# A change to a kernel

A Trainium2 kernel in raw Bass for eight cores. Each change is traced through the code before it is run; then its result is given, and at the end why.

## The inputs

The reference program's inputs, by name, type and shape, before any split over the cores:

~~~text
L0_attn_x: float32 [8, 256, 128]
L0_attn_W_q: float32 [128, 128]
L0_attn_W_k: float32 [128, 128]
L0_attn_W_v: float32 [128, 128]
L0_ffn_Wr1: float32 [128, 64]
L0_ffn_br1: float32 [64]
L0_ffn_ln_scale: float32 [64]
L0_ffn_ln_bias: float32 [64]
L0_ffn_Wr2: float32 [64, 8]
L0_ffn_br2: float32 [8]
L0_ffn_W1: float32 [8, 128, 1024]
L0_ffn_b1: float32 [8, 1024]
L0_ffn_W2: float32 [8, 512, 128]
L0_ffn_b2: float32 [8, 128]
L1_attn_conv1_w: float32 [512, 1, 5]
L1_attn_conv1_b: float32 [512]
L1_attn_conv2_w: float32 [128, 4, 5]
L1_attn_conv2_b: float32 [128]
L1_attn_ln0_g: float32 [128]
L1_attn_ln0_b: float32 [128]
L1_attn_Wq: float32 [4, 128, 128]
L1_attn_bq: float32 [4, 128]
L1_attn_Wk: float32 [4, 128, 128]
L1_attn_bk: float32 [4, 128]
L1_attn_Wv: float32 [4, 128, 128]
L1_attn_bv: float32 [4, 128]
L1_attn_lnA_g: float32 [4, 128]
L1_attn_lnA_b: float32 [4, 128]
L1_attn_W1: float32 [128, 512]
L1_attn_b1: float32 [512]
L1_attn_W2: float32 [512, 128]
L1_attn_b2: float32 [128]
L1_attn_ln2_g: float32 [128]
L1_attn_ln2_b: float32 [128]
L1_ffn_w1_w: float32 [512, 128]
L1_ffn_w1_s: float32 [512]
L1_ffn_w2_w: float32 [512, 128]
L1_ffn_w2_s: float32 [512]
L1_ffn_h1_w: float32 [512, 512]
L1_ffn_h1_s: float32 [512]
L1_ffn_h2_w: float32 [512, 512]
L1_ffn_h2_s: float32 [512]
L1_ffn_w3_w: float32 [128, 512]
L1_ffn_w3_s: float32 [128]
~~~

## The kernel

This version passes the check below. Parts that the changes do not touch are left out, as marked.

~~~python
from contextlib import ExitStack
import numpy as np
import concourse.bass as bass
from concourse import mybir
F32 = mybir.dt.float32
F32R = mybir.dt.float32r
ALU = mybir.AluOpType
ACT = mybir.ActivationFunctionType
AX = mybir.AxisListType
P = 128
CORES, N, D = 8, 256, 128
T = N // P
E, F = 8, 512
FC = F // P
R = D // 2
L = 4
HEADS = 16
HD = D // HEADS
TAPS, PAD = 5, 2
J = 4
STEPS = E * FC
W1SETS = 3
SLOTS = 5
# ... lines 24 to 29 left out
C1_PE, C1_VEC, C1_POOL = (0, 3), 1, 2
GELU_ORDER = (1, 0, 2, 3)
PE2 = [(0, 0), (0, 1), (0, 2), (3, 0), (3, 1), (3, 2)]
VEC2 = [(1, 2), (1, 3), (1, 4), (0, 3), (0, 4), (2, 2), (2, 3), (2, 4), (3, 3), (3, 4)]
# ... lines 34 to 40 stand in the diff
        for name, width in parts:
            self.at[name] = slice(self.n, self.n + width)
            self.n += width
    def __getitem__(self, name):
# ... lines 45 to 51 stand in the diff
TERN_CUTS = TERN["w3"].start // TERN_CUT
LATE = Cols(("c1_w", J * TAPS), ("c2_w", J * TAPS), ("c1_b", J), ("c2_b", 1), ("f_b1", FC), ("w1_s", FC), ("w2_s", FC),
            ("h1_s", FC), ("h2_s", FC), ("gain", L + 1), ("shift", L + 1), ("bq", L), ("swap", P), ("head", HEADS),
            ("head21", HEADS), ("headmask", D), ("cos_t", T * D), ("sin_t", T * D), ("cosF", N), ("sinF", N),
            ("ln2_g", D), ("ln2_b", D), ("w3_s", D))
ATT = Cols(*[(f"{i}{w}", n) for i in range(L) for w, n in (("kv", 2 * D), ("q", D), ("qsw", D))], ("f_w1", F), ("f_w2", F))
ROWS = Cols(("kv", L * 2 * D), ("f_b2", D))
class Steps:
    def __init__(self, sem, *steps):
        self.sem, self.first, self.n = sem, {}, 0
        for name, count in steps:
            assert name not in self.first
            self.first[name] = self.n
            self.n += count
    def after(self, name, k=0):
        return self.first[name] + k + 1
# ... lines 68 to 77 left out
def norm_steps(before=(), ends=("apply",), order=abreast):
# ... lines 79 to 83 left out
def build(nc, a, out):
    ctx = ExitStack()
    with ctx:
        def sb(name, shape, dt=F32):
            return ctx.enter_context(nc.sbuf_tensor(name, shape, dt))
        def sem(name):
            return ctx.enter_context(nc.semaphore(name))
        bank = [ctx.enter_context(nc.psum_tensor(f"bank{i}", [P, 512], F32)) for i in range(8)]
        first = sb("first", [P, FIRST.n])
        second = sb("second", [P, SECOND.n])
        router = sb("router", [P, ROUTER.n])
# ... lines 95 to 99 left out
        ident = second[:, SECOND["ident"]]
        x_t = second[:, SECOND["x_t"]].rearrange("p (t d) -> p t d", t=T)
        def col(name, k=0):
            at = LATE[name].start + k
            return late[:, at:at + 1]
        def tokens(v):
            return v.rearrange("p (t d) -> p t d", t=T)
        def tile(t):
# ... lines 108 to 114 stand in the diff
        offset = sb("offset", [P, 1])
        st = sb("st", [P, T, 6])
        mv = sb("mv", [P, T, 2])
# ... lines 118 to 124 left out
        kv_t = sb("kv_t", [P, T, D])
        sum_t = sb("sum_t", [P, T, D])
        x1_t = sb("x1_t", [P, T, D])
# ... lines 128 to 146 stand in the diff
        w1lo = sb("w1lo", [P, W1SETS, 2 * F], F32R)
        g = sb("g", [P, 2, N])
        p = sb("p", [P, 2, FC, N])
        acc = sb("acc", [P, T, D])
# ... lines 151 to 161 left out
        def in_slots(slot, *shape):
            at, size = slot * EXPERT.n, int(np.prod(shape))
# ... lines 164 to 185 left out
        ffh, h2, u, o_t = p[:, 0], p[:, 1], g, acc
# ... lines 187 to 191 left out
        tlo = sb("tlo", [P, TERN["w3"].start], F32R)
        first_got, second_got, router_got = sem("first_got"), sem("second_got"), sem("router_got")
        expert_got = [sem(f"expert_got{e}") for e in range(E)]
# ... lines 195 to 201 stand in the diff
        mix_pe = Steps(sem("mix_pe"), ("k", T), ("q", T), ("v", T), ("mean", 1), ("T", T))
        mix_act = Steps(sem("mix_act"), ("k2", T), ("k", T), ("q2", T), ("x1hi", T), ("x1F", T))
        mix_vec = Steps(sem("mix_vec"), ("clipk", 1), ("clipq", 1), ("kv", T), ("q", T),
                        *norm_steps(before=("gated", "sum")), ("x1lo", T))
# ... lines 206 to 217 stand in the diff
        x2_vec = Steps(sem("x2_vec"), *norm_steps())
        x2_pool = Steps(sem("x2_pool"), ("rstd", T), ("x2b", 1))
        tern_hi, tern_lo = sem("tern_hi"), sem("tern_lo")
        pool2 = [at for j in GELU_ORDER for at in POOL2.get(j, ())]
        conv_pe = Steps(sem("conv_pe"), ("T", T), ("tap1", len(C1_PE)), ("sum", T), *handed_pe(0))
        conv_act = Steps(sem("conv_act"), ("x2F", T), ("tap", TAPS),
                         *[x for j in GELU_ORDER for x in ((f"gelu{j}", 1), *((f"tap{at}", 1) for at in POOL2.get(j, ())))],
                         *handed_act(0))
        conv_vec = Steps(sem("conv_vec"), ("tap1", TAPS), ("q_bias", 1), ("tap2", len(VEC2)), ("both", 1), ("q_bias_sw", 1),
                         *norm_steps(before=("sum",), ends=("apply", "kv"), order=tile0_first))
        conv_pool = Steps(sem("conv_pool"), ("tap1", TAPS - 1), ("tap2", len(pool2) - 1), ("rstd", T))
        att_pe = [Steps(sem(f"att_pe{i}"), ("q", T), ("kmean", 1), ("kvm", 1), ("den", T), ("o0", 1), ("h_t0", 1), ("o1", 1),
                        ("h_t1", 1), *handed_pe(i + 1)) for i in range(L)]
        att_act = [Steps(sem(f"att_act{i}"), ("q0", 1), ("qsw0", 1), ("q1", 1), ("qp1", 1), ("qsw1", 1), ("hF0", 1), ("hF1", 1),
                         *handed_act(i + 1)) for i in range(L)]
        att_vec = [Steps(sem(f"att_vec{i}"), ("k0", 3), ("k1", 3), ("kmh", 1), ("q0", 2), ("qc1", 1), ("kvm", 1), ("qs1", 1),
                         ("den", 1), ("z", 1), *norm_steps(before=("oz", "sum"), order=tile0_first,
                                                           ends=("apply", "kv") if i + 1 < L else ("apply",))) for i in range(L)]
        att_pool = [Steps(sem(f"att_pool{i}"), ("kr0", 1), ("qp0", 1), ("rstd", T)) for i in range(L)]
        ffn_pe = Steps(sem("ffn_pe"), ("up", T * FC), ("down", T), ("T", T))
        ffn_act = Steps(sem("ffn_act"), ("gelu", T * FC))
# ... lines 239 to 241 left out
        ffn_vec = Steps(sem("ffn_vec"), *[(f"{n}{t}", 1) for n, t in ffn_order])
        ffn_pool = Steps(sem("ffn_pool"), ("irstd", T), ("orstd", T))
        ter_pe = Steps(sem("ter_pe"), ("gu", FC), ("h1", FC), ("h2", FC), ("y", T))
        behind = [(n, c) for c in range(FC + 1) for n, c in ((0, c), (1, c - 1)) if 0 <= c < FC]
        ter_act = Steps(sem("ter_act"), ("x3hi", T), *[(("silu", "hAhi")[n] + str(c), 1) for n, c in behind], ("h1", FC), ("h2", FC))
        ter_vec = Steps(sem("ter_vec"), ("x3lo", T), *[(("h", "hAlo")[n] + str(c), 1) for n, c in behind],
                        *[(f"{n}{c}", 1) for c in range(FC) for n in ("hBhi", "hBlo")], *norm_steps(order=in_turn))
        ter_pool = Steps(sem("ter_pool"), ("rstd", T))
        block = ctx.enter_context(nc.Block())
        def norm_parts(dve, steps, src, eps, ready=None, tag=""):
            def stats(t):
                if ready:
                    ready(t)
                nc.vector.bn_stats(st[:, t, :], src[t]).then_inc(steps.sem, 1)
            def aggr(t):
                dve.wait_ge(steps.sem, steps.after(f"{tag}stats{t}"))
# ... lines 258 to 262 left out
        def norm_apply(dve, steps, src, dst, power, t, tag=""):
            dve.wait_ge(power.sem, power.after(tag + "rstd", t))
            nc.vector.tensor_scalar(dst[:, t, :], src[t], mv[:, t, 0:1], rs[:, t:t + 1], ALU.subtract, ALU.mult).then_inc(steps.sem, 1)
        def normalise(dve, steps, src, dst, eps, power, before=(), ready=None, then=None, order=abreast):
            parts = (*before, *norm_parts(dve, steps, src, eps, ready).values())
# ... lines 268 to 277 left out
        def turn(pe, steps, src, dst, vec, name="apply", warm=None):
# ... lines 279 to 292 left out
        gate_bank, up_bank, route_bank = bank[4:6], bank[6:8], bank[2]
# ... lines 294 to 314 left out
        def _(sp):
# ... lines 316 to 327 left out
            for t in range(T):
                sp.wait_ge(ter_vec.sem, ter_vec.after(f"apply{t}"))
# ... lines 330 to 332 left out
        def _(pe):
            xF, wkv, wq = first[:, FIRST["xF"]], first[:, FIRST["wkv"]], second[:, SECOND["wq"]]
            pe.wait_ge(set_pool.sem, set_pool.after("mean_of"))
# ... lines 336 to 345 left out
            for t in range(T):
                pe.wait_ge(mix_vec.sem, mix_vec.after("kv", t))
                mm = nc.tensor.matmul(mean_bank[:, 0:D], mean_of[:], kv_t[:, t, :], start=(t == 0), stop=(t == T - 1))
            mm.then_inc(mix_pe.sem, 1)
            stay_warm(up_bank[1], 8)
            turn(pe, mix_pe, x1_t, x1_bank, mix_vec, warm=up_bank[1])
            def down(s):
# ... lines 353 to 355 left out
                if s == FC * (E - 1):
                    pe.wait_ge(route_vec.sem, route_vec.after("acc"))
                pe.wait_ge(moe_p, s + 1)
                at = EXPERT["w2"].start + j * D
                apart = e == E - 1
                for t in range(T):
                    mm = nc.tensor.matmul(y_bank[e][t], p[:, e % 2, j, tile(t)], expert[:, e % SLOTS, at:at + D],
                                          start=(j == 0 and (t == 0 or apart)), stop=(j == FC - 1 and (t == T - 1 or apart)))
                    if j == FC - 1:
# ... lines 365 to 385 stand in the diff
                for t in range(T):
                    mm = nc.tensor.transpose(route_bank[0:E, N + t * P:N + (t + 1) * P], wts[:, t, :], ident)
                mm.then_inc(route_pe.sem, 1)
            def route_bias():
                pe.wait_ge(route_act.sem, route_act.after("wT"))
# ... lines 391 to 397 stand in the diff
                hi, lo = w1hi[:, e % W1SETS], w1lo[:, e % W1SETS]
                if j == 0:
                    pe.wait_ge(w1_hi, 2 * e + 1)
# ... lines 401 to 422 left out
            def kv_weights(i):
                pe.wait_ge(set_pool.sem, set_pool.after("centred"))
                pe.wait_ge(kv_scaled, 2 * i + 1)
                nc.tensor.matmul(kv_w_bank[i][:, 0:2 * D], centred[:], gain_w[:, i, :], start=True, stop=True)
            def kv_biases(i):
                pe.wait_ge(kv_biased, i + 1)
                nc.tensor.matmul(kv_w_bank[i][:, 2 * D:4 * D], ones[:], shift_w[:, i, :], start=True, stop=True).then_inc(kv_made, 1)
            def early_kv(i, m, act, vec, between=None):
                for t in range(T):
                    pe.wait_ge(vec.sem, vec.after(f"sum{t}"))
                    nc.tensor.transpose(sum_turned[t], sum_t[:, t, :], ident).then_inc(m.sem, 1)
# ... lines 434 to 455 left out
            pe.wait_ge(set_pool.sem, set_pool.after("x2pad"))
            for n in range(len(C1_PE)):
                for k in range(TAPS):
                    mm = nc.tensor.matmul(conv_bank[n][:, 0:N], diag1[:, n * TAPS + k, :], x2F[:, k:k + N],
# ... lines 460 to 471 left out
            pe.wait_ge(conv_vec.sem, conv_vec.after("both"))
# ... lines 473 to 478 left out
            for i in range(L):
# ... lines 480 to 482 left out
                for t in range(T):
                    pe.wait_ge(was_act.sem, was_act.after(f"nF{t}"))
                    for n in range(2):
                        mm = nc.tensor.matmul(q_bank[t][:, tile(n)], q_w[:, i, tile(n)], nF[:, tile(t)], start=True, stop=True)
                    mm.then_inc(m.sem, 1)
                    pe.wait_ge(was_act.sem, was_act.after(f"k{t}"))
                    mm = nc.tensor.matmul(kmean, kg[:, t, :], mean_of[:, 0:1], start=(t == 0), stop=(t == T - 1))
# ... lines 490 to 528 left out
                        pe.wait_ge(ffn_act.sem, ffn_act.after("gelu", n - len(up1_bank)))
                    nc.tensor.matmul(up1_bank[n % len(up1_bank)][:, 0:P], fw1[:, c * P:(c + 1) * P], hF[:, tile(t)],
                                     start=True, stop=True).then_inc(ffn_pe.sem, 1)
            for t in range(T):
                nc.tensor.matmul(down_bank[t][:, 0:D], hF[:, tile(t)], ident, start=False, stop=False)
                for c in range(FC):
                    pe.wait_ge(ffn_act.sem, ffn_act.after("gelu", t * FC + c))
                    mm = nc.tensor.matmul(down_bank[t][:, 0:D], ffh[:, c, tile(t)], fw2[:, c, :], start=False, stop=(c == FC - 1))
# ... lines 537 to 549 left out
            for name, dst, hi, lo, got, n in (("h1", h1_bank, hAhi, hAlo, (ter_act, "hAhi"), "hAlo"),
# ... lines 551 to 560 left out
                for c in range(FC):
                    for k in range(FC - LAST_K, FC):
# ... lines 563 to 565 left out
                        mm = lo_product(dst[c][:, 0:N], tw(thi, name, k, c), lo[:, k, :], k == FC - 1)
                    mm.then_inc(ter_pe.sem, 1)
# ... lines 568 to 572 left out
            for t in range(T):
                for k in range(FC):
                    pe.wait_ge(ter_act.sem, ter_act.after("h2", k))
                    mm = nc.tensor.matmul(ty_bank[t][:, 0:D], h2[:, k, tile(t)], w3[:, k, :], start=False, stop=(k == FC - 1))
                mm.then_inc(ter_pe.sem, 1)
        @block.scalar
        def _(act):
            act.wait_ge(set_pool.sem, set_pool.after("warm"))
            nc.scalar.activation(warm[:, 1:2], warm[:, 0:1], ACT.Gelu_apprx_tanh)
            for n, (name, src) in enumerate((("k", k0_bank), ("q", q0_bank))):
# ... lines 583 to 586 left out
                if name == "k":
                    for t in range(T):
                        nc.scalar.copy(k_sb[:, t, :], k0_bank[t][:, 0:D]).then_inc(mix_act.sem, 1)
            def split_w1(e, part):
# ... lines 591 to 593 left out
                half = slice(F, 2 * F) if part == 0 else slice(0, F)
                nc.scalar.copy(w1hi[:, e % W1SETS, half], expert[:, e % SLOTS, EXPERT["w1"]][:, half]).then_inc(w1_hi, 1)
# ... lines 596 to 598 left out
            for t in range(T):
                act.wait_ge(mix_pe.sem, mix_pe.after("T", t))
                nc.scalar.copy(x1hi[:, tile(t)], x1_bank[t][:, tile(t)]).then_inc(mix_act.sem, 1)
            for t in range(T):
# ... lines 603 to 613 stand in the diff
            def split_tern(n):
                act.wait_ge(tern_got, 16)
                nc.scalar.copy(thi[:, tern_cut(n)], tern[:, tern_cut(n)]).then_inc(tern_hi, 1)
            def scaled_kv(i):
                act.wait_ge(att_got, 16)
                act.wait_ge(late_got, 16)
                act.wait_ge(moe_y, T * SLOTS)
                for dst, by in ((gain_w, "gain"), (shift_w, "shift")):
                    nc.scalar.mul(dst[:, i, :], att_w[:, ATT[f"{i}kv"]], col(by, i)).then_inc(kv_scaled, 1)
# ... lines 623 to 629 stand in the diff
                if s == 0:
                    act.wait_ge(router_got, 16)
                act.wait_ge(moe_gate, s + 1)
                if s >= 2:
                    act.wait_ge(moe_p, s - 1)
                at = ROUTER["e_b1"].start + e * 2 * FC + FC + j
                nc.scalar.activation(g[:, s % 2, :], gate_bank[s % 2][:, 0:N], ACT.Gelu_apprx_tanh,
                                     bias=router[:, at:at + 1]).then_inc(moe_gelu, 1)
                if e + 2 < E and j < 2:
                    split_w1(e + 2, j)
                if s in aside:
                    aside[s]()
            act.wait_ge(set_pool.sem, set_pool.after("warm"))
            nc.scalar.activation(warm[:, 1:2], warm[:, 0:1], ACT.Gelu)
            def keep_kv(i):
                act.wait_ge(kv_made, i + 1)
                nc.scalar.copy(kv_w[:, i, :], kv_w_bank[i][:]).then_inc(kv_kept, 1)
            def gained(i, t, src):
                return nc.scalar.activation(hF[:, tile(t)], src[:, tile(t)], ACT.Identity, scale=col("gain", i), bias=col("shift", i))
            def handed(i, m, pe, vec):
                if i < L:
                    for t in range(T):
                        act.wait_ge(pe.sem, pe.after("sumT", t))
                        nc.scalar.copy(sumF[:, t, :], sum_turned[t]).then_inc(m.sem, 1)
                if 1 <= i < L - 1:
                    keep_kv(i + 1)
                for t in range(T):
                    act.wait_ge(pe.sem, pe.after("hT", t))
                    if i < L:
                        nc.scalar.copy(nF[:, tile(t)], turn_bank[t][:, tile(t)]).then_inc(m.sem, 1)
# ... lines 660 to 666 left out
            for t in range(T):
                act.wait_ge(conv_pe.sem, conv_pe.after("T", t))
                nc.scalar.copy(x2F[:, PAD + t * P:PAD + (t + 1) * P], turn_bank[t][:, tile(t)]).then_inc(conv_act.sem, 1)
            act.wait_ge(late_got, 16)
            act.wait_ge(set_pool.sem, set_pool.after("x2pad"))
# ... lines 672 to 694 left out
            for i in range(L):
                m, pe = att_act[i], att_pe[i]
                was_act = att_act[i - 1] if i else conv_act
                for t in range(T):
                    act.wait_ge(pe.sem, pe.after("q", t))
                    for n, dst in enumerate((qg, qsg)):
                        nc.scalar.activation(dst[:, tile(t)], q_bank[t][:, tile(n)], ACT.Gelu,
                                             bias=q_bias[:, n * L + i:n * L + i + 1]).then_inc(m.sem, 1)
# ... lines 703 to 710 left out
            for n in range(T * FC):
                t, c = divmod(n, FC)
                act.wait_ge(ffn_pe.sem, ffn_pe.after("up", n))
                nc.scalar.activation(ffh[:, c, tile(t)], up1_bank[n % len(up1_bank)][:, 0:P], ACT.Gelu,
                                     bias=col("f_b1", c)).then_inc(ffn_act.sem, 1)
            nc.scalar.activation(warm[:, 2:3], warm[:, 0:1], ACT.Silu)
            for t in range(T):
                act.wait_ge(ffn_pe.sem, ffn_pe.after("T", t))
                nc.scalar.copy(x3hi[:, tile(t)], turn_bank[t][:, tile(t)]).then_inc(ter_act.sem, 1)
            for n, c in behind:
                if n == 0:
# ... lines 722 to 724 left out
                    nc.scalar.activation(u[:, c % 2, :], tgate_bank[c][:, 0:N], ACT.Silu, scale=col("w1_s", c)).then_inc(ter_act.sem, 1)
                else:
                    act.wait_ge(ter_vec.sem, ter_vec.after(f"h{c}"))
                    nc.scalar.copy(hAhi[:, c, :], ffh[:, c, :]).then_inc(ter_act.sem, 1)
            nc.scalar.activation(warm[:, 3:4], warm[:, 0:1], ACT.Gelu)
            for name, scale, src in (("h1", "h1_s", h1_bank), ("h2", "h2_s", h2_bank)):
                for c in range(FC):
# ... lines 732 to 734 left out
                    nc.scalar.activation(h2[:, c, :], src[c][:, 0:N], ACT.Gelu, scale=col(scale, c)).then_inc(ter_act.sem, 1)
        @block.vector
        def _(dve):
# ... lines 738 to 742 left out
            for t in range(T):
                dve.wait_ge(mix_act.sem, mix_act.after("k", t))
                dve.wait_ge(mix_pe.sem, mix_pe.after("v", t))
                nc.vector.scalar_tensor_tensor(out=kv_t[:, t, :], in0=v0_bank[t][:, 0:D], scalar=rn[:, 0, t:t + 1], in1=k_sb[:, t, :],
                                               op0=ALU.mult, op1=ALU.mult).then_inc(m.sem, 1)
            dve.wait_ge(mix_pool.sem, mix_pool.after("rq"))
            for t in range(T):
                nc.vector.tensor_scalar(q_t[:, t, :], q0_bank[t][:, 0:D], rn[:, 1, t:t + 1], None, ALU.mult).then_inc(m.sem, 1)
            dve.wait_ge(mix_pe.sem, mix_pe.after("mean"))
            sums = [sum_t[:, t, :] for t in range(T)]
            def gated(t):
                dve.wait_ge(m.sem, m.after("q", t))
                nc.vector.tensor_tensor(sums[t], q_t[:, t, :], mean_bank[:, 0:D], ALU.mult).then_inc(m.sem, 1)
            def with_x(t):
                dve.wait_ge(m.sem, m.after(f"gated{t}"))
                nc.vector.tensor_tensor(sums[t], sums[t], x_t[:, t, :], ALU.add).then_inc(m.sem, 1)
            def summed(t):
                dve.wait_ge(m.sem, m.after(f"sum{t}"))
            normalise(dve, m, sums, x1_t, 1e-5, mix_pool, (gated, with_x), summed)
            for t in range(T):
# ... lines 763 to 831 stand in the diff
                nc.vector.tensor_tensor(acc[:], tokens(route_bank[:, 0:N]), acc[:], ALU.add).then_inc(route_vec.sem, 1)
            def add_tile(e, t):
                n = ADDED.index(e)
                dve.wait_ge(moe_y, T * e + t + 1 if e == E - 1 else T * (READY[e] + 1))
                if n == 0:
                    after("weight")
                elif e == BIAS_AT:
                    after("acc")
                else:
                    dve.wait_ge(moe_acc, T * (n - 1) + t + 1)
                nc.vector.scalar_tensor_tensor(out=acc[:, t, :], in0=y_bank[e][t], scalar=wts[:, t, e:e + 1],
                                               in1=(x1_t if n == 0 else acc)[:, t, :], op0=ALU.mult, op1=ALU.add).then_inc(moe_acc, 1)
            def add(e):
                for t in range(T):
                    add_tile(e, t)
            def kv_bias(i):
# ... lines 848 to 850 left out
                nc.vector.tensor_tensor(shift_w[0:1, i, :], shift_w[0:1, i, :], rows[0:1, at:at + 2 * D], ALU.add).then_inc(kv_biased, 1)
            def diagonals():
                dve.wait_ge(late_got, 16)
                for n, j in enumerate(C1_PE):
                    for k in range(TAPS):
                        nc.vector.tensor_scalar(diag1[:, n * TAPS + k, :], ident, col("c1_w", j * TAPS + k), None,
                                                ALU.mult).then_inc(diags, 1)
                        yield
                for n, (j, k) in enumerate(PE2):
# ... lines 860 to 870 stand in the diff
                    dve.wait_ge(moe_y, T * (e - 1))
                dve.wait_ge(moe_up, s + 1)
                dve.wait_ge(moe_gelu, s + 1)
                at = ROUTER["e_b1"].start + e * 2 * FC + j
                nc.vector.scalar_tensor_tensor(out=p[:, e % 2, j, :], in0=up_bank[s % 2][:, 0:N], scalar=router[:, at:at + 1],
                                               in1=g[:, s % 2, :], op0=ALU.add, op1=ALU.mult).then_inc(moe_p, 1)
                for f in aside.get(s, ()):
                    f()
                if s >= MAKE_FROM:
# ... lines 880 to 882 left out
            def last_expert(t):
                add_tile(E - 1, t)
            def added(t):
                dve.wait_ge(moe_acc, T * (E - 1) + t + 1)
            normalise(dve, x2_vec, [acc[:, t, :] for t in range(T)], x2_t, 1e-5, x2_pool, (last_expert,), added)
# ... lines 888 to 890 left out
            dve.wait_ge(set_pool.sem, set_pool.after("x2pad"))
            inner = slice(PAD, PAD + N)
            for k in range(TAPS):
                c1, w = c1F[:, C1_VEC, inner], col("c1_w", C1_VEC * TAPS + k)
                if k == 0:
                    nc.vector.tensor_scalar(c1, x2F[:, 0:N], w, None, ALU.mult).then_inc(m.sem, 1)
                else:
                    dve.wait_ge(m.sem, m.after("tap1", k - 1))
                    nc.vector.scalar_tensor_tensor(out=c1, in0=x2F[:, k:k + N], scalar=w, in1=c1,
                                                   op0=ALU.mult, op1=ALU.add).then_inc(m.sem, 1)
            dve.wait_ge(q_biased, L)
            at = LATE["bq"].start
            nc.vector.tensor_tensor(q_bias[:, 0:L], q_bias_bank[:, 0:L], late[:, at:at + L], ALU.add).then_inc(m.sem, 1)
            for n, (j, k) in enumerate(VEC2):
                c2, w = c2F[:, n % 2, :], col("c2_w", j * TAPS + k)
                dve.wait_ge(conv_act.sem, conv_act.after(f"gelu{j}"))
                if n == 0:
                    nc.vector.tensor_scalar(c2, c1F[:, j, k:k + N], w, col("c2_b"), ALU.mult, ALU.add).then_inc(m.sem, 1)
                elif n == 1:
                    nc.vector.tensor_scalar(c2, c1F[:, j, k:k + N], w, None, ALU.mult).then_inc(m.sem, 1)
# ... lines 911 to 932 left out
            for i in range(L):
# ... lines 934 to 942 left out
                def turned_q(t, part):
                    dst, src, at, by = ((qc, qg, "q", "cosF"), (qs, qsg, "qsw", "sinF"))[part]
# ... lines 945 to 978 left out
            def with_gain(t):
                nc.vector.scalar_tensor_tensor(out=xhat[:, t, :], in0=downs[t], scalar=mv[:, t, 0:1], in1=late[:, LATE["ln2_g"]],
                                               op0=ALU.subtract, op1=ALU.mult).then_inc(m.sem, 1)
            def with_shift(t):
# ... lines 983 to 986 left out
                nc.vector.scalar_tensor_tensor(out=sums[t], in0=xhat[:, t, :], scalar=rs[:, t:t + 1], in1=x2b_t[:, t, :],
                                               op0=ALU.mult, op1=ALU.add).then_inc(m.sem, 1)
# ... lines 989 to 992 left out
            parts = {**norm_parts(dve, m, downs, 1e-12, down_sum, "i"), "igain": with_gain, "iapply": with_shift,
# ... lines 994 to 997 left out
            for t in range(T):
                dve.wait_ge(ter_act.sem, ter_act.after("x3hi", t))
                nc.vector.tensor_tensor(x3lo[:, tile(t)], turn_bank[t][:, tile(t)], x3hi[:, tile(t)].bitcast(F32),
                                        ALU.subtract).then_inc(m.sem, 1)
            for n, c in behind:
                if n == 0:
                    dve.wait_ge(ter_act.sem, ter_act.after(f"silu{c}"))
                    nc.vector.scalar_tensor_tensor(out=ffh[:, c, :], in0=tup_bank[c][:, 0:N], scalar=col("w2_s", c), in1=u[:, c % 2, :],
                                                   op0=ALU.mult, op1=ALU.mult).then_inc(m.sem, 1)
                else:
                    dve.wait_ge(ter_act.sem, ter_act.after(f"hAhi{c}"))
                    nc.vector.tensor_tensor(hAlo[:, c, :], ffh[:, c, :], hAhi[:, c, :].bitcast(F32), ALU.subtract).then_inc(m.sem, 1)
            for c in range(FC):
# ... lines 1011 to 1013 left out
                nc.vector.tensor_tensor(hBlo[:, c, :], h2[:, c, :], hBhi[:, c, :].bitcast(F32), ALU.subtract).then_inc(m.sem, 1)
            def last_sum(t):
                dve.wait_ge(ter_pe.sem, ter_pe.after("y", t))
            normalise(dve, m, [ty_bank[t][:, 0:D] for t in range(T)], o_t, 1e-5, ter_pool, (), last_sum, order=in_turn)
        @block.gpsimd
# ... lines 1019 to 1025 stand in the diff
            nc.gpsimd.memset(warm[:], 0.0).then_inc(set_pool.sem, 1)
            nc.gpsimd.memset(offset[:], 0.21).then_inc(set_pool.sem, 1)
            pool.wait_ge(set_pool.sem, set_pool.after("half"))
            for n, name in enumerate(("clipk", "clipq")):
                pool.wait_ge(mix_vec.sem, mix_vec.after(name))
                nc.gpsimd.tensor_tensor(rn[:, n, :], ssq[:, n, :], minus_half[:, 0:T], ALU.pow).then_inc(mix_pool.sem, 1)
            def split_w1(e, part):
                pool.wait_ge(w1_hi, 2 * e + part + 1)
                half = slice(F, 2 * F) if part == 0 else slice(0, F)
                nc.gpsimd.tensor_tensor(w1lo[:, e % W1SETS, half], expert[:, e % SLOTS, EXPERT["w1"]][:, half],
                                        w1hi[:, e % W1SETS, half].bitcast(F32), ALU.subtract).then_inc(w1_lo, 1)
            def split_tern(n):
                pool.wait_ge(tern_hi, n + 1)
                nc.gpsimd.tensor_tensor(tlo[:, tern_cut(n)], tern[:, tern_cut(n)], thi[:, tern_cut(n)].bitcast(F32),
                                        ALU.subtract).then_inc(tern_lo, 1)
            split_w1(0, 0)
            norm_power(pool, mix_pool, mix_vec)
            split_w1(0, 1)
            for e in range(1, E):
# ... lines 1045 to 1054 stand in the diff
                split_w1(e, 0)
                split_w1(e, 1)
            norm_power(pool, x2_pool, x2_vec)
            c1 = c1F[:, C1_POOL, PAD:PAD + N]
            for k in range(1, TAPS):
# ... lines 1060 to 1062 left out
                nc.gpsimd.tensor_tensor(c1, tap[:, 0, :] if k == 1 else c1, tap[:, k, :], ALU.add).then_inc(conv_pool.sem, 1)
            for n in range(1, len(pool2)):
# ... lines 1065 to 1067 left out
                nc.gpsimd.tensor_tensor(c2P[:], tap2[0] if n == 1 else c2P[:], tap2[n], ALU.add).then_inc(conv_pool.sem, 1)
            norm_power(pool, conv_pool, conv_vec)
            nc.gpsimd.tensor_tensor(x2b_t[:], x2_t[:], late[:, LATE["ln2_b"]].unsqueeze(1).to_broadcast([P, T, D]),
                                    ALU.add).then_inc(x2_pool.sem, 1)
            for i in range(L):
                act, m = att_act[i], att_pool[i]
                pool.wait_ge(att_vec[i].sem, att_vec[i].after("k0", 2))
                nc.gpsimd.tensor_tensor(kr0[:], kc[:, 0, :], ks[:, 0, :], ALU.add).then_inc(m.sem, 1)
                pool.wait_ge(act.sem, act.after("q0"))
                nc.gpsimd.tensor_scalar(qp[:, tile(0)], qg[:, tile(0)], 0.21, None, ALU.add).then_inc(m.sem, 1)
                split_tern(i)
                norm_power(pool, m, att_vec[i])
            split_tern(L)
            pool.wait_ge(tern_got, 16)
            nc.gpsimd.tensor_tensor(w3, w3, late[:, LATE["w3_s"]].unsqueeze(1).to_broadcast([P, FC, D]), ALU.mult).then_inc(w3_scaled, 1)
# ... lines 1083 to 1085 left out
def constants():
    f = np.float32
    inv = f(1.0) / f(10000.0) ** (np.arange(0, D, 2, dtype=f) / f(D))
    freqs = np.repeat(np.arange(N, dtype=f)[:, None] * inv[None, :], 2, axis=-1)
# ... lines 1090 to 1099 stand in the diff
    }
def by_tile(x):
    return x.reshape(-1, P, x.shape[-1]).transpose(1, 0, 2).reshape(P, -1)
def packed(cols, parts):
    m = np.concatenate([np.asarray(parts[n], np.float32).reshape(P, -1) for n in cols.at], axis=1)
    assert m.shape == (P, cols.n)
    return np.ascontiguousarray(m)
def kernel(**inputs):
    import concourse.bacc as _bacc
    from concourse.bass_utils import run_bass_kernel_spmd as _run
    v = {n: np.asarray(x) for n, x in inputs.items()}
    c = constants()
    def column(x):
        return x.reshape(-1, P).T
    def row(x):
        return np.broadcast_to(x.reshape(1, -1), (P, x.size))
    def below(x):
        return np.concatenate([x, np.zeros((P - x.shape[0], x.shape[1]), np.float32)], axis=0)
# ... lines 1118 to 1125 stand in the diff
        "tern": packed(TERN, {
            "w12": np.concatenate([v["L1_ffn_w1_w"].T, v["L1_ffn_w2_w"].T], axis=1), "h1": by_tile(v["L1_ffn_h1_w"].T),
            "h2": by_tile(v["L1_ffn_h2_w"].T), "w3": by_tile(v["L1_ffn_w3_w"].T)}),
        "late": packed(LATE, {
            "c1_w": v["L1_attn_conv1_w"].reshape(D, J * TAPS), "c2_w": v["L1_attn_conv2_w"].reshape(D, J * TAPS),
            "c1_b": v["L1_attn_conv1_b"].reshape(D, J), "c2_b": column(v["L1_attn_conv2_b"]), "f_b1": column(v["L1_attn_b1"]),
            "w1_s": column(v["L1_ffn_w1_s"]), "w2_s": column(v["L1_ffn_w2_s"]), "h1_s": column(v["L1_ffn_h1_s"]),
            "h2_s": column(v["L1_ffn_h2_s"]),
            "gain": np.concatenate([v["L1_attn_ln0_g"][None], v["L1_attn_lnA_g"]]).T,
            "shift": np.concatenate([v["L1_attn_ln0_b"][None], v["L1_attn_lnA_b"]]).T,
            "bq": v["L1_attn_bq"].T, "swap": c["ident"][swapped],
            "ln2_g": row(v["L1_attn_ln2_g"]), "ln2_b": row(v["L1_attn_ln2_b"]), "w3_s": row(v["L1_ffn_w3_s"]), **c}),
        "att_w": packed(ATT, {
            **{f"{i}kv": np.concatenate([v["L1_attn_Wk"][i], v["L1_attn_Wv"][i]], axis=1) for i in range(L)},
            **{f"{i}q": v["L1_attn_Wq"][i] for i in range(L)}, **{f"{i}qsw": v["L1_attn_Wq"][i][:, swapped] for i in range(L)},
# ... lines 1141 to 1148 left out
             "second": packed(SECOND, {"wq": wq, "x_t": by_tile(x[b]), "ident": c["ident"]}), **shared} for b in range(CORES)]
# ... lines 1150 to 1155 left out
~~~

## The check

Each version is built for the chip and then run in the instruction-level simulator with its race detector on. The run must end, and the outputs must be finite and agree with the reference within bounds. A version can fail by a data race, a semaphore race, a deadlock, NaN or inf, wrong values, a read of memory that it has not written, or a refusal by the build. The simulator fills memory that was never written with NaN and refuses most reads of bytes that still belong to an earlier tile.

## Change 1, to the kernel above

~~~diff
--- before.py
+++ after.py
@@ -34,7 +34,6 @@
 POOL2 = {0: [(1, 0), (1, 1)], 3: [(2, 0), (2, 1)]}
 TERN_CUT = 1024
 LAST_K = 2
-EULER = float(np.exp(1.0))
 class Cols:
     def __init__(self, *parts):
         self.at, self.n = {}, 0
@@ -45,7 +44,7 @@
         return self.at[name]
 FIRST = Cols(("xF", N), ("wkv", 2 * D))
 SECOND = Cols(("wq", D), ("x_t", T * D), ("ident", P))
-ROUTER = Cols(("wr1", R), ("br1", R), ("r_g", R), ("r_b", R), ("wr2", E), ("br2", E), ("earlier", E * E),
+ROUTER = Cols(("wr1", R), ("br1", R), ("r_g", 1), ("r_b", 1), ("wr2", E), ("br2", E), ("number", E),
               ("e_b1", 2 * FC * E), ("e_b2", D))
 EXPERT = Cols(("w1", 2 * F), ("w2", FC * D))
 TERN = Cols(("w12", 2 * F), ("h1", FC * F), ("h2", FC * F), ("w3", FC * D))
@@ -108,7 +107,6 @@
             return slice(t * P, (t + 1) * P)
         mean_of = sb("mean_of", [P, P])
         minus_half = sb("minus_half", [P, 2 * T])
-        euler = sb("euler", [P, T])
         ones = sb("ones", [P, P])
         centred = sb("centred", [P, P])
         warm = sb("warm", [P, 4])
@@ -128,19 +126,17 @@
         x1F = sb("x1F", [P, N])
         x1hi = sb("x1hi", [P, N], F32R)
         x1lo = sb("x1lo", [P, N], F32R)
-        hr = sb("hr", [P, T, R])
-        hg = sb("hg", [P, T, R])
+        hn = sb("hn", [P, T, R])
         rstat = (sb("rst", [P, T, 6]), sb("rmv", [P, T, 2]), sb("rve", [P, T]), sb("rrs", [P, T]))
         hT = sb("hT", [R, N])
-        lg = sb("lg", [P, T, E])
-        cmp1 = sb("cmp1", [P, T, E, E])
-        cmp2 = sb("cmp2", [P, T, E, E])
-        rank = sb("rank", [P, T, E])
-        top1 = sb("top1", [P, T, E])
-        top2 = sb("top2", [P, T, E])
-        l1 = sb("l1", [P, T])
-        l2 = sb("l2", [P, T])
-        ratio = sb("ratio", [P, T])
+        best = sb("best", [P, T, E])
+        which = sb("which", [P, T, E], mybir.dt.uint32)
+        whichf = sb("whichf", [P, T, 2])
+        behind_by = sb("behind_by", [P, T])
+        lead = sb("lead", [P, T])
+        both = sb("both", [P, T, E])
+        apart = sb("apart", [P, T, E])
+        twice = sb("twice", [P, T, E])
         wts = sb("wts", [P, T, E])
         wT = sb("wT", [E, N])
         w1hi = sb("w1hi", [P, W1SETS, 2 * F], F32R)
@@ -195,7 +191,7 @@
         tern_got, late_got, att_got, rows_got = sem("tern_got"), sem("late_got"), sem("att_got"), sem("rows_got")
         out_put = sem("out_put")
         w3_scaled = sem("w3_scaled")
-        set_pool = Steps(sem("set_pool"), *[(name, 1) for name in ("mean_of", "half", "euler", "ones", "pads", "x2pad", "warm",
+        set_pool = Steps(sem("set_pool"), *[(name, 1) for name in ("mean_of", "half", "ones", "pads", "x2pad", "warm",
                                                                    "offset", "centred")])
         q_scaled, q_biased = sem("q_scaled"), sem("q_biased")
         kv_scaled, kv_biased, kv_made, kv_kept = sem("kv_scaled"), sem("kv_biased"), sem("kv_made"), sem("kv_kept")
@@ -206,12 +202,11 @@
         mix_pool = Steps(sem("mix_pool"), ("rk", 1), ("rq", 1), ("rstd", T))
         w1_hi, w1_lo = sem("w1_hi"), sem("w1_lo")
         route_pe = Steps(sem("route_pe"), ("h", 1), ("hT", 1), ("logit", 1), ("wT", 1), ("b2", 1))
-        route_act = Steps(sem("route_act"), ("gelu", 1), ("hT", 1), ("wT", 1))
-        route_vec = Steps(sem("route_vec"), ("h", 1), ("stats", T), ("aggr", T), ("eps", 1), ("gain", T), ("apply", T),
-                          ("logit", 1), ("above", 1), ("tie", 1), ("tie_earlier", 1), ("beats", 1), ("rank", 1), ("top1", 1),
-                          ("top2", 1), ("l1", 1), ("second", 1), ("l2", 1), ("less", 1), ("part2", 1), ("parts", 1), ("total", 1),
-                          ("recip", 1), ("weight", 1), ("acc", 1))
-        route_pool = Steps(sem("route_pool"), ("rstd", 1), ("ratio", 1))
+        route_act = Steps(sem("route_act"), ("gelu", 1), ("lead", 1), ("wT", 1))
+        route_vec = Steps(sem("route_vec"), ("stats", T), ("aggr", T), ("eps", 1), ("norm", T), ("best", T), ("which", T),
+                          ("less", 1), ("whichf", 1), ("first", T), ("apart", T), ("both", T), ("twice", T), ("weight", 1),
+                          ("acc", 1))
+        route_pool = Steps(sem("route_pool"), ("rstd", 1))
         moe_gate, moe_up, moe_gelu, moe_p = sem("moe_gate"), sem("moe_up"), sem("moe_gelu"), sem("moe_p")
         moe_y, moe_acc = sem("moe_y"), sem("moe_acc")
         diags = sem("diags")
@@ -365,21 +360,28 @@
                         mm.then_inc(moe_y, 1)
             def route_h():
                 pe.wait_ge(router_got, 16)
+                pe.wait_ge(set_pool.sem, set_pool.after("ones"))
                 pe.wait_ge(mix_act.sem, mix_act.after("x1F", T - 1))
                 for t in range(T):
+                    nc.tensor.matmul(route_bank[:, t * R:(t + 1) * R], ones[0:1, :], router[0:1, ROUTER["br1"]],
+                                     start=(t == 0), stop=False)
+                for t in range(T):
                     mm = nc.tensor.matmul(route_bank[:, t * R:(t + 1) * R], x1F[:, tile(t)], router[:, ROUTER["wr1"]],
-                                          start=True, stop=True)
+                                          start=False, stop=(t == T - 1))
                 mm.then_inc(route_pe.sem, 1)
             def route_turn():
-                pe.wait_ge(route_act.sem, route_act.after("gelu"))
-                for t in range(T):
-                    mm = nc.tensor.transpose(route_bank[0:R, N + t * P:N + (t + 1) * P], hg[:, t, :], ident)
+                for t in range(T):
+                    pe.wait_ge(route_vec.sem, route_vec.after("norm", t))
+                    mm = nc.tensor.transpose(route_bank[0:R, N + t * P:N + (t + 1) * P], hn[:, t, :], ident)
                 mm.then_inc(route_pe.sem, 1)
             def route_logits():
-                pe.wait_ge(route_act.sem, route_act.after("hT"))
+                pe.wait_ge(route_act.sem, route_act.after("gelu"))
+                for t in range(T):
+                    nc.tensor.matmul(route_bank[:, t * E:(t + 1) * E], ones[0:1, :], router[0:1, ROUTER["br2"]],
+                                     start=(t == 0), stop=False)
                 for t in range(T):
                     mm = nc.tensor.matmul(route_bank[:, t * E:(t + 1) * E], hT[:, tile(t)], router[0:R, ROUTER["wr2"]],
-                                          start=True, stop=True)
+                                          start=False, stop=(t == T - 1))
                 mm.then_inc(route_pe.sem, 1)
             def route_weights():
                 pe.wait_ge(route_vec.sem, route_vec.after("weight"))
@@ -391,7 +393,7 @@
                 for t in range(T):
                     mm = nc.tensor.matmul(route_bank[:, tile(t)], wT[:, tile(t)], router[0:E, ROUTER["e_b2"]], start=True, stop=True)
                 mm.then_inc(route_pe.sem, 1)
-            aside = {1: route_h, 8: route_turn, 10: route_logits, 16: route_weights, 18: route_bias}
+            aside = {1: route_h, 8: route_turn, 11: route_logits, 19: route_weights, 21: route_bias}
             pe.wait_ge(mix_act.sem, mix_act.after("x1hi", T - 1))
             for s in range(STEPS):
                 e, j = divmod(s, FC)
@@ -603,11 +605,12 @@
                 act.wait_ge(mix_vec.sem, mix_vec.after("x1lo", t))
                 nc.scalar.copy(x1F[:, tile(t)], x1_bank[t][:, tile(t)]).then_inc(mix_act.sem, 1)
             def route_gelu():
-                act.wait_ge(route_vec.sem, route_vec.after("apply", T - 1))
-                nc.scalar.activation(hg[:], hg[:], ACT.Gelu_apprx_tanh).then_inc(route_act.sem, 1)
-            def route_hT():
                 act.wait_ge(route_pe.sem, route_pe.after("hT"))
-                nc.scalar.copy(hT[:], route_bank[0:R, N:2 * N]).then_inc(route_act.sem, 1)
+                nc.scalar.activation(hT[:], route_bank[0:R, N:2 * N], ACT.Gelu_apprx_tanh, scale=router[0:R, ROUTER["r_g"]],
+                                     bias=router[0:R, ROUTER["r_b"]]).then_inc(route_act.sem, 1)
+            def route_lead():
+                act.wait_ge(route_vec.sem, route_vec.after("less"))
+                nc.scalar.activation(lead[:], behind_by[:], ACT.Tanh, scale=0.5).then_inc(route_act.sem, 1)
             def route_wT():
                 act.wait_ge(route_pe.sem, route_pe.after("wT"))
                 nc.scalar.copy(wT[:], route_bank[0:E, N:2 * N]).then_inc(route_act.sem, 1)
@@ -623,7 +626,7 @@
             def scaled_q(i):
                 at = slice(ATT[f"{i}q"].start, ATT[f"{i}qsw"].stop)
                 nc.scalar.mul(q_w[:, i, :], att_w[:, at], col("gain", i)).then_inc(q_scaled, 1)
-            aside = {6: route_gelu, 9: route_hT, 17: route_wT, **{25 + i: lambda i=i: scaled_kv(i) for i in range(L)},
+            aside = {9: route_gelu, 15: route_lead, 20: route_wT, **{25 + i: lambda i=i: scaled_kv(i) for i in range(L)},
                      29: lambda: scaled_q(0)}
             for s in range(STEPS):
                 e, j = divmod(s, FC)
@@ -763,69 +766,56 @@
                 dve.wait_ge(mix_act.sem, mix_act.after("x1hi", t))
                 nc.vector.tensor_tensor(x1lo[:, tile(t)], x1_bank[t][:, tile(t)], x1hi[:, tile(t)].bitcast(F32),
                                         ALU.subtract).then_inc(m.sem, 1)
-            full, small = [P, T, E, E], [P, T, E]
-            other, own = lg[:].unsqueeze(2).to_broadcast(full), lg[:].unsqueeze(3).to_broadcast(full)
-            earlier = router[:, ROUTER["earlier"]].rearrange("p (e f) -> p e f", e=E).unsqueeze(1).to_broadcast(full)
-            br1, r_g, r_b = (router[:, ROUTER[n]] for n in ("br1", "r_g", "r_b"))
+            number = router[:, ROUTER["number"]]
             rst, rmv, rve, rrs = rstat
+            hidden = [route_bank[:, t * R:(t + 1) * R] for t in range(T)]
+            logits = [route_bank[:, t * E:(t + 1) * E] for t in range(T)]
+            first_of = [route_bank[:, (T + t) * E:(T + t + 1) * E] for t in range(T)]
             def after(name, k=0):
                 dve.wait_ge(route_vec.sem, route_vec.after(name, k))
             def route_hidden():
                 dve.wait_ge(route_pe.sem, route_pe.after("h"))
-                nc.vector.tensor_tensor(hr[:], route_bank[:, 0:T * R].rearrange("p (t d) -> p t d", t=T),
-                                        br1.unsqueeze(1).to_broadcast([P, T, R]), ALU.add).then_inc(route_vec.sem, 1)
-                after("h")
-                for t in range(T):
-                    nc.vector.bn_stats(rst[:, t, :], hr[:, t, :]).then_inc(route_vec.sem, 1)
+                for t in range(T):
+                    nc.vector.bn_stats(rst[:, t, :], hidden[t]).then_inc(route_vec.sem, 1)
                 for t in range(T):
                     after("stats", t)
                     nc.vector.bn_aggr(rmv[:, t, :], rst[:, t, :]).then_inc(route_vec.sem, 1)
                 after("aggr", T - 1)
                 nc.vector.tensor_scalar(rve[:], rmv[:, :, 1], 1e-6, None, ALU.add).then_inc(route_vec.sem, 1)
-                for t in range(T):
-                    nc.vector.scalar_tensor_tensor(out=hg[:, t, :], in0=hr[:, t, :], scalar=rmv[:, t, 0:1], in1=r_g,
-                                                   op0=ALU.subtract, op1=ALU.mult).then_inc(route_vec.sem, 1)
             def route_norm():
                 dve.wait_ge(route_pool.sem, route_pool.after("rstd"))
                 for t in range(T):
-                    after("gain", t)
-                    nc.vector.scalar_tensor_tensor(out=hg[:, t, :], in0=hg[:, t, :], scalar=rrs[:, t:t + 1], in1=r_b,
+                    nc.vector.tensor_scalar(hn[:, t, :], hidden[t], rmv[:, t, 0:1], rrs[:, t:t + 1],
+                                            ALU.subtract, ALU.mult).then_inc(route_vec.sem, 1)
+            def route_best():
+                dve.wait_ge(route_pe.sem, route_pe.after("logit"))
+                for t in range(T):
+                    nc.vector.max(best[:, t, :], logits[t]).then_inc(route_vec.sem, 1)
+            def route_which():
+                for t in range(T):
+                    after("best", t)
+                    nc.vector.max_index(which[:, t, :], best[:, t, :], logits[t]).then_inc(route_vec.sem, 1)
+                nc.vector.tensor_tensor(behind_by[:], best[:, :, 1], best[:, :, 0], ALU.subtract).then_inc(route_vec.sem, 1)
+            def route_first():
+                after("which", T - 1)
+                nc.vector.tensor_copy(whichf[:], which[:, :, 0:2]).then_inc(route_vec.sem, 1)
+                after("whichf")
+                for t in range(T):
+                    nc.vector.tensor_scalar(first_of[t], number, whichf[:, t, 0:1], None, ALU.is_equal).then_inc(route_vec.sem, 1)
+            def route_second():
+                for dst, op in ((apart, ALU.subtract), (both, ALU.add)):
+                    for t in range(T):
+                        after("first", t)
+                        nc.vector.scalar_tensor_tensor(out=dst[:, t, :], in0=number, scalar=whichf[:, t, 1:2], in1=first_of[t],
+                                                       op0=ALU.is_equal, op1=op).then_inc(route_vec.sem, 1)
+            def route_weights():
+                dve.wait_ge(route_act.sem, route_act.after("lead"))
+                for t in range(T):
+                    after("both", t)
+                    nc.vector.scalar_tensor_tensor(out=twice[:, t, :], in0=apart[:, t, :], scalar=lead[:, t:t + 1], in1=both[:, t, :],
                                                    op0=ALU.mult, op1=ALU.add).then_inc(route_vec.sem, 1)
-            def route_compare():
-                dve.wait_ge(route_pe.sem, route_pe.after("logit"))
-                nc.vector.tensor_tensor(lg[:], route_bank[:, 0:T * E].rearrange("p (t e) -> p t e", t=T),
-                                        router[:, ROUTER["br2"]].unsqueeze(1).to_broadcast([P, T, E]), ALU.add).then_inc(route_vec.sem, 1)
-                after("logit")
-                nc.vector.tensor_tensor(cmp1[:], other, own, ALU.is_gt).then_inc(route_vec.sem, 1)
-                nc.vector.tensor_tensor(cmp2[:], other, own, ALU.is_equal).then_inc(route_vec.sem, 1)
-                after("tie")
-                nc.vector.tensor_tensor(cmp2[:], cmp2[:], earlier, ALU.mult).then_inc(route_vec.sem, 1)
-            def route_rank():
-                after("tie_earlier")
-                nc.vector.tensor_tensor(cmp1[:], cmp1[:], cmp2[:], ALU.add).then_inc(route_vec.sem, 1)
-                after("beats")
-                nc.vector.tensor_reduce(rank[:], cmp1[:], AX.X, ALU.add).then_inc(route_vec.sem, 1)
-                after("rank")
-                nc.vector.tensor_scalar(top1[:], rank[:], 0.5, None, ALU.is_lt).then_inc(route_vec.sem, 1)
-                nc.vector.tensor_scalar(top2[:], rank[:], 1.0, None, ALU.is_equal).then_inc(route_vec.sem, 1)
-                nc.vector.tensor_reduce(l1[:], lg[:], AX.X, ALU.max).then_inc(route_vec.sem, 1)
-            def route_second():
-                after("top2")
-                nc.vector.tensor_tensor(wts[:], lg[:], top2[:], ALU.mult).then_inc(route_vec.sem, 1)
-                after("second")
-                nc.vector.tensor_reduce(l2[:], wts[:], AX.X, ALU.add).then_inc(route_vec.sem, 1)
-                after("l2")
-                nc.vector.tensor_tensor(l2[:], l2[:], l1[:], ALU.subtract).then_inc(route_vec.sem, 1)
-            def route_weights():
-                dve.wait_ge(route_pool.sem, route_pool.after("ratio"))
-                nc.vector.tensor_tensor(top2[:], top2[:], ratio[:].unsqueeze(2).to_broadcast(small), ALU.mult).then_inc(route_vec.sem, 1)
-                after("part2")
-                nc.vector.tensor_tensor(top2[:], top2[:], top1[:], ALU.add).then_inc(route_vec.sem, 1)
-                nc.vector.tensor_scalar(l1[:], ratio[:], 1.0, None, ALU.add).then_inc(route_vec.sem, 1)
-                after("total")
-                nc.vector.reciprocal(l1[:], l1[:]).then_inc(route_vec.sem, 1)
-                after("recip")
-                nc.vector.tensor_tensor(wts[:], top2[:], l1[:].unsqueeze(2).to_broadcast(small), ALU.mult).then_inc(route_vec.sem, 1)
+                after("twice", T - 1)
+                nc.vector.tensor_scalar(wts[:], twice[:], 0.5, None, ALU.mult).then_inc(route_vec.sem, 1)
             def add_bias():
                 dve.wait_ge(route_pe.sem, route_pe.after("b2"))
                 dve.wait_ge(moe_acc, T * ADDED.index(BIAS_AT))
@@ -860,11 +850,11 @@
                     nc.vector.tensor_scalar(diag2[:, n, :], ident, col("c2_w", j * TAPS + k), None, ALU.mult).then_inc(diags, 1)
                     yield
             making = diagonals()
-            aside = {3: [route_hidden], 6: [route_norm], 11: [route_compare], 12: [route_rank], 13: [route_second], 15: [route_weights],
+            aside = {2: [route_hidden], 5: [route_norm], 12: [route_best], 13: [route_which], 14: [route_first], 15: [route_second], 17: [route_weights],
                      18: [lambda: add(0)], 19: [lambda: add(3)], 20: [lambda: add(2)], 22: [lambda: add(1)], 23: [add_bias],
                      24: [lambda: add(4)], 26: [lambda: kv_bias(0)], 27: [lambda: add(5), lambda: kv_bias(1)], 28: [lambda: kv_bias(2)],
                      29: [lambda: kv_bias(3)], 31: [lambda: add(6)]}
-            MAKE_FROM = 15
+            MAKE_FROM = 16
             for s in range(STEPS):
                 e, j = divmod(s, FC)
                 if e >= 2 and j < 2:
@@ -1019,7 +1009,6 @@
         def _(pool):
             nc.gpsimd.memset(mean_of[:], 1.0 / N).then_inc(set_pool.sem, 1)
             nc.gpsimd.memset(minus_half[:], -0.5).then_inc(set_pool.sem, 1)
-            nc.gpsimd.memset(euler[:], EULER).then_inc(set_pool.sem, 1)
             nc.gpsimd.memset(ones[:], 1.0).then_inc(set_pool.sem, 1)
             nc.gpsimd.memset(c1F[:], 0.0).then_inc(set_pool.sem, 1)
             nc.gpsimd.memset(x2F[:], 0.0).then_inc(set_pool.sem, 1)
@@ -1045,10 +1034,6 @@
                 if e == 2:
                     pool.wait_ge(route_vec.sem, route_vec.after("eps"))
                     nc.gpsimd.tensor_tensor(rstat[3][:], rstat[2][:], minus_half[:, 0:T], ALU.pow).then_inc(route_pool.sem, 1)
-                if e == 5:
-                    pool.wait_ge(set_pool.sem, set_pool.after("euler"))
-                    pool.wait_ge(route_vec.sem, route_vec.after("less"))
-                    nc.gpsimd.tensor_tensor(ratio[:], euler[:], l2[:], ALU.pow).then_inc(route_pool.sem, 1)
                 if e == 6:
                     pool.wait_ge(second_got, 16)
                     nc.gpsimd.tensor_scalar(centred[:], ident, 1.0 / D, None, ALU.subtract).then_inc(set_pool.sem, 1)
@@ -1090,10 +1075,9 @@
     cos, sin = np.cos(freqs), np.sin(freqs) * np.where(np.arange(D) % 2 == 0, f(-1), f(1))
     head = np.arange(D) // HD
     of = (head[:, None] == np.arange(HEADS)[None, :]).astype(f)
-    e = np.arange(E)
     return {
         "ident": np.eye(P, dtype=f),
-        "earlier": np.broadcast_to((e[None, :] < e[:, None]).astype(f).reshape(1, E * E), (P, E * E)),
+        "number": np.broadcast_to(np.arange(E, dtype=f).reshape(1, E), (P, E)),
         "cos_t": by_tile(cos), "sin_t": by_tile(sin), "cosF": cos.T, "sinF": sin.T,
         "head": of, "head21": of * f(0.21),
         "headmask": np.where(head[:, None] == head[None, :], f(1.0 / N), f(0)),
@@ -1118,8 +1102,9 @@
     swapped = np.arange(D) ^ 1
     shared = {
         "router": packed(ROUTER, {
-            "wr1": v["L0_ffn_Wr1"], "br1": row(v["L0_ffn_br1"]), "r_g": row(v["L0_ffn_ln_scale"]), "r_b": row(v["L0_ffn_ln_bias"]),
-            "wr2": below(v["L0_ffn_Wr2"]), "br2": row(v["L0_ffn_br2"]), "earlier": c["earlier"], "e_b1": column(v["L0_ffn_b1"]),
+            "wr1": v["L0_ffn_Wr1"], "br1": row(v["L0_ffn_br1"]), "r_g": below(v["L0_ffn_ln_scale"][:, None]),
+            "r_b": below(v["L0_ffn_ln_bias"][:, None]),
+            "wr2": below(v["L0_ffn_Wr2"]), "br2": row(v["L0_ffn_br2"]), "number": c["number"], "e_b1": column(v["L0_ffn_b1"]),
             "e_b2": below(v["L0_ffn_b2"])}),
         "expert": np.ascontiguousarray(np.stack([packed(EXPERT, {"w1": v["L0_ffn_W1"][e], "w2": by_tile(v["L0_ffn_W2"][e])})
                                                  for e in range(E)])),
~~~

### Trace

1. Hunks in order.
 - Constants: `EULER` goes.
 - `ROUTER`: `r_g` and `r_b` become 1 column wide, and `earlier` (64) becomes `number` (8).
 - SBUF: `euler`, `hr`, `hg`, `lg`, `cmp1/2`, `rank`, `top1/2`, `l1/l2` and `ratio` go. `hn`, `best`, `which` (uint32), `whichf`, `behind_by`, `lead`, `both`, `apart` and `twice` come.
 - Step lists: `set_pool` loses `euler`; `route_act`, `route_vec` and `route_pool` are rewritten.
 - PE: bias matmuls of K=1 into `route_bank` (bank 2); `route_turn` waits per tile; asides are 1, 8, 11, 19, 21.
 - ACT: Gelu from PSUM to `hT`, Tanh to `lead`; asides are 9, 15, 20.
 - DVE: new routing chain at 2, 5, 12, 13, 14, 15, 17; `MAKE_FROM` becomes 16.
 - Pool: the euler memset and the `e == 5` block go.
 - Host: `number` and the columns `r_g`, `r_b`.

2. `set_pool` counts. The memsets run mean_of, half, ones, c1F (pads), x2F (x2pad), warm, offset, then centred at e == 6. The list now reads mean_of, half, ones, pads, x2pad, warm, offset, centred. Each name keeps its own increment, and `ones` is 3.

3. `route_vec` counts. stats 1-2, aggr 3-4, eps 5, norm 6-7, best 8-9, which 10-11, less 12, whichf 13, first 14-15, apart 16-17, both 18-19, twice 20-21, weight 22, acc 23. Issue order: `route_hidden` gives 2+2+1, `route_norm` 2, `route_best` 2, `route_which` two indices and then the subtraction, `route_first` copy and two, `route_second` loops dst outside so apart, apart, both, both, then twice, twice, weight. All match. `route_act` is gelu 1, lead 2, wT 3, at ACT steps 9, 15, 20: in order.

4. `route_h`. Waits: router DMA, `ones`, x1F of tile 1. The bias matmul has lhsT `ones[0:1, :]` (1x128) and rhs `br1` (1x64). t=0 has start=True, clearing bank 2's bits in all four quadrants; t=1 with start=False finds columns 64..127 clear and overwrites. Both data matmuls then add. Would a second start clear the first group? None has one. `down` already uses this shape of flags, with start only at the first t.

5. `route_hidden` at DVE step 2 reads `hidden[t]` from PSUM after `h`, issued at PE step 1. Stats, aggr and eps each wait on the producer; the stride `rmv[:, :, 1]` is unchanged. Pool at e == 2 waits for eps (5) and writes `rrs`. Pool's earlier e == 1 splits need w1_hi up to 4. The ACT loop splits only experts 2 and up, so expert 1 must be split before it (those lines are left out). No cycle follows: DVE step 5 waits for Pool, which waits for DVE step 2.

6. `route_norm`: one PSUM input, two pointer scalars, both fp32. `rmv` was already waited for by `after("aggr", T - 1)` in `route_hidden`. The removed `gain` wait had guarded an intermediate that no longer exists.

7. `route_turn` waits `norm` 0, then writes bank 2 columns 256..383, while `norm` 1 may still read columns 64..127 of bank 2. Is this a bank conflict? `route_norm` follows step 5's product (moe_p 6) and precedes step 6's (moe_p 7). PE's `up_bank[0]` for step 8 is the bank that step 6's product reads, so a correct up matmul must have moe_p at 7 before it. The VectorE queue is strict FIFO, so 7 comes after norm 1. That wait lies in lines left out; the printed loop begins with the weight waits of the step, and the aside's place is not shown. If the aside stood ahead of those matmuls, the known bound would be only 6. The likely placement, after the step's gate and up matmuls, closes it; this is the riskiest spot.

8. ACT step 9 waits for `hT` (both transposes) and reads `route_bank[0:64, 256:512]` into `hT` [64, 256]. Scale and bias are [64, 1] from partition 0; on the host `below(x[:, None])` gives 128x1. `router_got` is waited for at s == 0. The affine now acts per feature on partitions, which is right after the transpose.

9. PE step 11 waits for gelu, so ACT has left bank 2 and DVE's norm is older. Bias and data go to columns 0..15, start at t=0 only; the bias rows have K=1, the data K=64. Hidden data under them is dead.

10. DVE step 12: `max` of 8 values into 8. Step 13: `max_index` waits per tile; its values are PSUM and its maxima SBUF. PSUM has one tensor input here; the match pair is exempt from that rule anyway. `behind_by` = second - first reads both tiles of `best`; the loop waited for best 1.

11. Step 14: uint32 is converted to fp32 (0..7 exact), waited. `first_of[t]` is columns 16..31 of bank 2, a 4-byte dtype at aligned addresses, legal under the Trainium skill's "PSUM — Partial Sum Buffer". Who else touches bank 2 then? PE next writes it in `route_weights` after `weight` (22); ACT next at step 20. Nobody at steps 12-17.

12. Step 15: inputs are `number` in SBUF and `first_of` in PSUM, so one PSUM tensor. apart = second - first, both = second + first. ACT step 15 waits for less (12), produced at DVE step 13. Step 17: twice = apart*tanh(d/2) + both, with d = l2 - l1. The second expert gets 1+tanh, the first 1-tanh; halved they are sigmoid(d) and 1-sigmoid(d), the softmax over two. Each read waits: `both` t, `lead`, `twice` 1.

13. Cycles in the new places. PE 11 waits for ACT 9, which waits for PE 8, which waits for DVE 5. DVE 12 waits for PE 11. DVE 17 waits for ACT 15, which waits for DVE 13. PE 19 waits for DVE 17, ACT 20 for PE 19, PE 21 for ACT 20, DVE 23 for PE 21. Each points backward. DVE step 18 `add(0)` needs weight from 17.

14. The removed Pool block took the waits for euler and less. Do the later splits lose a guard for `w1lo`? `pool.wait_ge(w1_hi, 2 * e + part + 1)` still stands; ACT's own wait before writing that set is left out, and it gates each half.

15. `MAKE_FROM` 16. Diagonals: 2*5 + 6 = 16 yields. Steps 16..31 are 16 trips, so even one per trip makes all of them; 15 had given 17. The call itself is left out.

16. Names. `apart = e == E - 1` is local to PE's `down`, so DVE's `apart` is the buffer. No printed line still reads a removed name. `e` removed from `constants` has no printed reader. SBUF shrinks.

17. Weighing: nothing certain was found. Values agree algebraically, counts match, and fp32 rounding differs only slightly. The riskiest access is the tile-0 transpose beside norm 1's read, expected to be closed by the up-bank reuse wait before PE's aside at step 8. A pass is the forecast, with a bank conflict as the alternative.

Verdict before the run: it passes the check (chance of passing: 80 in 100).

### Result

The version passed the check. It also gave the right result on a Trainium2 chip.

## Why change 1 passed

A near version failed with a data race:

~~~text
PsumBankConflict: PSUM bank conflict (core 0): PE WRITE(bank2) and the earlier Activation READ(bank2) both use PSUM bank 2, partitions 0-31, and nothing orders them: the earlier instruction is Activation instruction #15 and engine PE is only synchronized with Activation instructions through #13.
Prior Instruction I-1027 : ACT TensorCopy wait:S[mix_vec]>=20 out=[dt.float32@x1F_set+128:[[256, 128], [1, 128]]] in=[dt.float32@bank2_set+128:[[512, 128], [1, 128]]]  update:S[mix_act]++1
[cut]
~~~

From that version to this one:

~~~diff
--- before.py
+++ after.py
@@ -362,11 +362,11 @@
                 pe.wait_ge(router_got, 16)
                 pe.wait_ge(set_pool.sem, set_pool.after("ones"))
+                pe.wait_ge(mix_act.sem, mix_act.after("x1F", T - 1))
                 for t in range(T):
                     nc.tensor.matmul(route_bank[:, t * R:(t + 1) * R], ones[0:1, :], router[0:1, ROUTER["br1"]],
-                                     start=True, stop=False)
-                pe.wait_ge(mix_act.sem, mix_act.after("x1F", T - 1))
+                                     start=(t == 0), stop=False)
                 for t in range(T):
                     mm = nc.tensor.matmul(route_bank[:, t * R:(t + 1) * R], x1F[:, tile(t)], router[:, ROUTER["wr1"]],
-                                          start=False, stop=True)
+                                          start=False, stop=(t == T - 1))
                 mm.then_inc(route_pe.sem, 1)
             def route_turn():
@@ -376,11 +376,11 @@
                 mm.then_inc(route_pe.sem, 1)
             def route_logits():
+                pe.wait_ge(route_act.sem, route_act.after("gelu"))
                 for t in range(T):
                     nc.tensor.matmul(route_bank[:, t * E:(t + 1) * E], ones[0:1, :], router[0:1, ROUTER["br2"]],
-                                     start=True, stop=False)
-                pe.wait_ge(route_act.sem, route_act.after("gelu"))
+                                     start=(t == 0), stop=False)
                 for t in range(T):
                     mm = nc.tensor.matmul(route_bank[:, t * E:(t + 1) * E], hT[:, tile(t)], router[0:R, ROUTER["wr2"]],
-                                          start=False, stop=True)
+                                          start=False, stop=(t == T - 1))
                 mm.then_inc(route_pe.sem, 1)
             def route_weights():
~~~

The riskiest place is the start of each accumulation in `route_bank`, which is bank 2. Tile 1's copy into `x1F` also reads it: the message shows `bank2_set+128` as its input. Here `pe.wait_ge(mix_act.sem, mix_act.after("x1F", T - 1))` stands before the K=1 bias matmuls, so both copies have finished.

In the near version that wait stood after the bias matmuls. PE had waited for `x1hi`, so it was "only synchronized with Activation instructions through #13", while the `x1F` copy of tile 1 is #15. The printed part of the message does not show the PE instruction. It is a bias matmul of `route_h`: in the diff only those PE writes to bank 2 stood ahead of the `x1F` wait and now stand behind it, and PE reaches `route_logits` only after that wait. Disjoint columns do not help: by the message and the PSUM page, bank and partitions decide.

`route_logits` had the same fault in shape: its bias matmuls came before the wait for `gelu`, whose ACT instruction reads bank 2. That conflict was not run on its own.

The near version also set `start=True` for both tiles. By the PSUM page the second clears the bits of the whole bank, so tile 0's data matmul would overwrite its bias. `start=(t == 0)` avoids this: tile 1 finds clear bits and overwrites, and then both data matmuls add. The wrong values were not run.

The trace in hindsight. The forecast was right. Step 4 carried much of it: it traced the start flags correctly and listed the `x1F` wait, but never said that this wait keeps PE off bank 2 while ACT copies `x1F`. Step 9 made that argument for the logits: "PE step 11 waits for gelu, so ACT has left bank 2".

Step 4 is false in "with start only at the first t": for e = 7, `apart` is true and `down` starts at both t.

Steps 5, 7, 14 and 15 leaned on left-out lines. Step 7 guessed the aside's place; the passing run reports no conflict between the tile 0 transpose and the norm read of tile 1.

To carry over. When a bias matmul is put in front of an accumulation, check that the wait for every other engine's last read of that PSUM bank stands before the bias matmul, and that only the first matmul issued there sets start when groups open at once share the bank and a quadrant.
